# A change to a kernel

A Trainium2 kernel in raw Bass. Each change is traced through the code before it is run; then its result is given, and at the end why.

## The inputs

From the reference program:

~~~python
kernel_name = 'mk_xattn_ffn_d1_seqx_r4_f78b94'
~~~

The reference program's inputs, by name, type and shape:

~~~text
x: float32 [4, 512, 256]
ctx_1024: float32 [4, 1024, 256]
mask_BxS2_ik0: int32 [4, 1024]
L0_xattn_w_q: float32 [256, 256]
L0_xattn_w_k: float32 [256, 256]
L0_xattn_w_v: float32 [256, 256]
L0_xattn_w_o: float32 [256, 256]
L0_ffn_ln1_weight: float32 [256]
L0_ffn_ln1_bias: float32 [256]
L0_ffn_ln2_weight: float32 [256]
L0_ffn_ln2_bias: float32 [256]
L0_ffn_qkv_weight: float32 [384, 256]
L0_ffn_proj_weight: float32 [256, 256]
L0_ffn_router_weight: float32 [8, 256]
L0_ffn_moe_w1: float32 [8, 256, 512]
L0_ffn_moe_w2: float32 [8, 512, 256]
~~~

## The kernel

This version passes the check below. Parts that the changes do not touch are left out, as marked.

~~~python
import numpy as np
import collections
import concourse.bass as bass
from concourse import mybir
from contextlib import ExitStack
F32 = mybir.dt.float32
F32R = mybir.dt.float32r
BF16 = mybir.dt.bfloat16
I32 = mybir.dt.int32
U32 = mybir.dt.uint32
ALU = mybir.AluOpType
ACT = mybir.ActivationFunctionType
AX = mybir.AxisListType
P = 128
B, SQ, SK, D = 4, 512, 1024, 256
H, DK = 16, 16
KC = D // P
QT, KT = SQ // P, SK // P
NT = B * QT
EPS = 1e-5
MASKED = -10000.0
PAIRS = 4
UNITS = 2 * B
QUADS = 2 * UNITS
GROUPS = QUADS * KT
R_MASK = 3 * DK
R_MAX = R_MASK + 1
R_ALL = R_MAX + 2
HALF = 64
def lead(quad):
    return 3 + 0.25 * max(quad - 5, 0)
GROUP_COST = 2.3
JOB_COST = {"q": 1.4, "k": 1.4, "v": 1.4, "oP": 1.4, "xT": 1.0, "oT": 1.0, "out": 0.5}
def attention_order():
    def maxes(quad):
        return [("max", quad, hp, qt, kh) for hp in range(2) for qt in range(QT) for kh in range(2)] + [("nm", quad), ("mxt", quad)]
    before = [("rate", 0), ("xn", 0), ("w", "q"), ("c", 0, 1), ("w", "k"), ("mask", 0), ("xT", 0), ("k", 0, 1, 0), ("k", 0, 1, 1), ("rope", 0, 1), ("c", 0, 0),
              ("q", 0, 0), ("q", 0, 1), ("rope", 0, 2), ("k", 0, 0, 0), ("k", 0, 0, 1), ("rope", 0, 0), ("w", "v"), ("w", "o")]
# ... lines 39 to 58 left out
    def when(g):
        return begins[int(g)] + (g - int(g)) * lengths[int(g)]
    def place(time):
        g = next(g for g in range(GROUPS) if begins[g + 1] > time)
        return g + (time - begins[g]) / lengths[g]
    for quad in range(1, QUADS):
        first, last = when(max(8 * (quad - 1) - lead(quad - 1), 0)), when(8 * quad - lead(quad))
        todo = maxes(quad)
        timed += [(place(first + (last - first) * n / (len(todo) - 1)), j) for n, j in enumerate(todo[:-1])] + [(place(last) + 0.6, todo[-1])]
    timed.sort(key=lambda x: x[0])
    late = 1 + max(int(t) for t, j in timed if j[0] in ("max", "nm", "mxt"))
    def steps_of(g):
# ... lines 71 to 74 left out
        first, later = rest[:1], rest[1:]
        early = tops[:1] if len(tops) > 2 else []
        tops = tops[len(early):]
        steps = [("score", 4 * g)] + [("job", j) for j in early + first] + [("score", 4 * g + 1)] + [("job", j) for j in tops[:1]] + [("score", 4 * g + 2)]
        steps += [("weigh", g - 1)] * (g > 0) + [("score", 4 * g + 3)]
        for n in range(max(len(tops) - 1, len(later))):
            steps += [("job", j) for j in tops[1 + n:2 + n] + later[n:n + 1]]
        return steps
    steps = [steps_of(g) for g in range(GROUPS)]
    after = [("moments", 0), ("warm", GROUPS), ("out", QUADS - 1), ("warm", GROUPS + 1), ("oT1", B - 1), ("warm", GROUPS + 2), ("oP1", B - 1, 0), ("tile0", 0), ("oP1", B - 1, 1)]
    after += [("root0", 0), ("again0", 0), ("root0", 1), ("rates0", 0)]
    order = before + [j for now in steps for what, j in now if what in ("job", "finish")] + after
    index = {j: n for n, j in enumerate(order)}
    assert len(index) == len(order)
    for b in range(1, B):
        assert index[("xT", b)] < index[("out", 4 * (b - 1))]
        assert b < 2 or index[("oT", b - 2)] < index[("xn", b)] and index[("oP", b - 2, 1)] < index[("xT", b)]
        assert index[("q", b, 1)] < index.get(("oT", b - 1), len(order))
        assert all(index[("v", b - 1, g, 1)] < index[("c", b, g)] for g in range(2))
    return order, index, before, steps, after
WARM = {GROUPS: 3, GROUPS + 1: 3, GROUPS + 2: 8}
FILL = 684
FILL_AT = range(5, 62)
def cross_attention(nc, ctx, io, xt, wide, narrow, values, ident, mv1, rates, split_dram, list_dram):
    order, index, before, group_steps, after = attention_order()
    def sb(name, shape, dt=F32):
        return ctx.enter_context(nc.sbuf_tensor(name, shape, dt))
    def sem(name):
        return ctx.enter_context(nc.semaphore(name))
# ... lines 104 to 129 left out
    NP = 8
# ... lines 131 to 140 left out
    q_dram = nc.dram_tensor("q_pieces", [B, 3, 2, P, SQ], F32, kind="Internal").ap()
    k_dram = nc.dram_tensor("k_pieces", [B, R_MAX, H, SK], F32, kind="Internal").ap()
# ... lines 143 to 159 left out
    BY_DVE = {("rope", 0, 2), ("rope", 0, 0)}
    def turned_by_dve(j):
        return ("rope", j[1], 2 if j[0] == "q" else j[2]) in BY_DVE
    def on_pe(j):
        return j[0] in ("xT", "q", "k", "v", "max", "mxt", "out", "oT", "oT0", "oT1", "oP", "oP0", "oP1", "warm")
    def on_act(j):
        return j[0] in ("w", "xT", "v", "mxt", "oT", "oT0", "oT1", "root0") or (j[0] in ("q", "k") and not turned_by_dve(j))
    def lo_by_pool(j):
        return j[0] == "c" and j[1] > 0 or j in (("w", "v"), ("w", "o"))
    def on_dve(j):
        return j[0] in ("xn", "xT", "max", "nm", "out", "oT", "oT0", "oT1", "oP", "oP1", "moments", "tile0", "again0", "rates0") or j in (("c", 0, 0), ("c", 0, 1)) or j in BY_DVE or (j[0] in ("q", "k") and turned_by_dve(j)) or (j[0] == "w" and not lo_by_pool(j))
    def on_pool(j):
        return lo_by_pool(j) or (j[0] == "rope" and j not in BY_DVE)
    def counted(mine):
        n, out = 0, {}
        for j in order:
            if mine(j):
                n += 1
                out[j] = n
        return out
    pe_no, act_no, dve_no, pool_no = counted(on_pe), counted(on_act), counted(on_dve), counted(on_pool)
    def in_ring(j):
        return j[0] in ("q", "k", "v", "mxt", "score")
    ring = [j for j in before if in_ring(j)]
    for now in group_steps:
        ring += [("score", j) if what == "score" else j for what, j in now if what == "score" or what in ("begin", "job") and in_ring(j)]
    ring_no = {j: n for n, j in enumerate(ring)}
    wide_slot, wide_before, held = {}, {}, None
    for j in order:
        if j[0] == "pair" or on_pe(j) and not in_ring(j):
            if j[0] == "oP1":
                wide_slot[j], wide_before[j] = held, None
                continue
            n = len(wide_slot) % 2 if held is None else 1 - held
            wide_slot[j] = n
            wide_before[j] = next((i for i in reversed(list(wide_slot)[:-1]) if wide_slot[i] == n), None)
            if j[0] == "oP0":
                held = n
    def by_pe(j):
        return pe_done, pe_no[j]
    def by_act(j):
        return act_done, act_no[j]
    def by_dve(j):
        return dve_done, dve_no[j]
    def by_pool(j):
        return pool_done, pool_no[j]
    def by_splitter(j):
        return by_pool(j) if lo_by_pool(j) else by_dve(j)
    def by_turner(j):
        return by_dve(j) if j in BY_DVE else by_pool(j)
    def turned(j):
        return {"oT0": slice(0, 1), "oT1": slice(1, KC)}.get(j[0], slice(0, KC))
    def slot_of(j):
        return narrow[ring_no[j] % 3][:, :] if in_ring(j) else wide[wide_slot[j]]
    def emptied(j):
        if j[0] == "score":
            return exp_done, j[1] + 1
        if j[0] == "pair":
            return exp_done, 4 * j[1] + 2
        return by_act(j) if in_ring(j) and not (j[0] in ("q", "k") and turned_by_dve(j)) else by_dve(j)
    def slot_emptied(j):
        if in_ring(j):
            return emptied(ring[ring_no[j] - 3]) if ring_no[j] >= 3 else None
        return emptied(wide_before[j]) if wide_before[j] and wide_before[j][0] != "warm" else None
    def score_bank(n):
        return wide[wide_slot["pair", n // 4]][:, n % 4, :] if ("pair", n // 4) in wide_slot and n % 4 < 2 else narrow[ring_no["score", n] % 3][:, :]
    def last_before(j, kinds):
        return next((i for i in reversed(order[:index[j]]) if i[0] in kinds), None)
    blocks = [j for j in order if j[0] == "rope"]
    in_sets = [j for j in blocks if j != ("rope", 0, 2)]
    def set_of(b, part):
        return 2 if (b, part) == (0, 2) else in_sets.index(("rope", b, part)) % 2
    def sets_stored(j):
        i = set_of(*j[1:])
        return turned_out[i], 48 * (1 if i == 2 else in_sets.index(j) // 2 + 1)
    def set_before(j):
        return in_sets[in_sets.index(j) - 2] if j in in_sets[2:] else None
    c_blocks = [(j[1], j[2]) for j in order if j[0] == "c" and j[1:] != (0, 0)]
    k_blocks = [j for j in blocks if j[2] < 2]
    def kept(j):
        n = k_blocks.index(j)
        return keep_in[n % 2], 16 * (n // 2 + 1)
    block = ctx.enter_context(nc.Block())
    @block.sync
    def _(sp):
        def load_x(b):
            sp.dma_start(xt[:, QT * b:QT * b + QT, :],
                         io["x"][SQ * b:SQ * b + SQ, :].rearrange("(t p) d -> p t d", p=P)).then_inc(x_in[b], 16)
        def load_context(b, g):
            n = c_blocks.index((b, g))
            if n > 0:
                sp.wait_ge(*by_splitter(("c", *c_blocks[n - 1])))
            sp.dma_start(craw[:, :, :], io["ctxT"][:, SK * b + 512 * g:SK * b + 512 * g + 512].rearrange("(k p) t -> p k t", p=P)).then_inc(c_in, 16)
        def load_keep(b, g):
            n = k_blocks.index(("rope", b, g))
            if n >= 2:
                sp.wait_ge(*by_turner(k_blocks[n - 2]))
            sp.dma_start(keep[n % 2][:, :].bitcast(I32), io["mask"].rearrange("(b k) p -> b (k p)", b=B)[b:b + 1, 512 * g:512 * g + 512].to_broadcast([P, 512])).then_inc(keep_in[n % 2], 16)
        def store_turned(b, part):
            sp.wait_ge(*by_turner(("rope", b, part)))
            i = set_of(b, part)
            for n, src in enumerate((turn_a, turn_a, turn_b) if part == 2 else (turn_a, turn_b, turn_a)):
                if part == 2:
                    dst = q_dram[b, n].rearrange("e p t -> p e t")
                else:
                    dst = k_dram[b, DK * n:DK * n + DK, :, 512 * part:512 * part + 512].rearrange("(e d) h t -> (d h) e t", e=2)
                sp.dma_start(dst, src[i][:, :, :]).then_inc(turned_out[i], 16)
        def stored(b, part):
            sp.wait_ge(*sets_stored(("rope", b, part)))
        def landed(u, heads):
            return quad_in if u == 0 and heads.start == 0 else stack_in[u % 3]
        def freed(u):
            if u >= 3:
                sp.wait_ge(score_ready, 64 * (u - 2))
        def load_queries(u, heads=slice(0, PAIRS)):
            b, c = divmod(u, 2)
            freed(u)
            stored(b, 2)
            q = q_dram[b].rearrange("a e (d c i h) t -> c i (a e d) h t", c=2, i=2, h=PAIRS)[c]
            for i in range(2):
                sp.dma_start(qst[u % 3][HALF * i:HALF * i + R_MASK, heads, :].bitcast(F32), q[i][:, heads, :]).then_inc(landed(u, heads), 16)
        def load_keys(u, heads=slice(0, PAIRS), parts=(0, 1)):
            b, c = divmod(u, 2)
            freed(u)
            for part in parts:
                stored(b, part)
            if c == 0:
                sp.wait_ge(shut_out[b], 16)
            tokens = slice(512 * parts[0], 512 * parts[-1] + 512)
            k = k_dram[b].rearrange("r (c i h) t -> c i r h t", c=2, i=2)[c]
            for i in range(2):
                sp.dma_start(kst[u % 3][HALF * i:HALF * i + R_MAX, heads, tokens].bitcast(F32), k[i][:, heads, tokens]).then_inc(landed(u, heads), 16)
        def load_table(half):
            sp.dma_start(tab[:, half, :, :], io["tab"][:, half]).then_inc(tab_in[half], 16)
        def load_max_rows(quad):
            u, h = quad // 2, 2 * (quad % 2)
            sp.wait_ge(*by_act(("mxt", quad)))
            for i in range(2):
                r = HALF * i
                sp.dma_start(qst[u % 3][r + R_MAX:r + R_ALL, h:h + 2, :].rearrange("a h t -> a (h t)").bitcast(F32),
                             mxp[4 * i:4 * i + 4, :]).then_inc(maxrow_in[quad % 2], 16)
# ... lines 301 to 358 left out
    def turn(engine, step, settle, b, part):
# ... lines 360 to 362 left out
        cos, sin = (tab[:, part % 2, n, :].unsqueeze(1).to_broadcast([P, 2, 512]) for n in range(2))
        if part < 2 and not taken:
            n = k_blocks.index(("rope", b, part))
            step(engine.tensor_scalar(keep[n % 2][:, :], keep[n % 2][:, :].bitcast(I32), 0.0, 0.0, ALU.is_equal, ALU.is_equal))
            settle()
            step(engine.tensor_tensor(a[:, :, :], a[:, :, :], keep[n % 2][:, :].unsqueeze(1).to_broadcast([P, 2, 512]), ALU.mult))
            settle()
        if part < 2 or not taken:
            step(engine.tensor_tensor(z[:, :, :], a[:, :, :], cos, ALU.mult))
            settle()
# ... lines 373 to 380 left out
    def lower(engine, lo, raw, hi):
        return engine.tensor_tensor(lo[:, :, :], raw[:, :, :], hi[:, :, :].bitcast(F32), ALU.subtract)
    @block.gpsimd
    def _(pool):
        steps = [0]
        def step(ins):
            steps[0] += 1
            ins.then_inc(pool_step, 1)
        def settle():
            pool.wait_ge(pool_step, steps[0])
# ... lines 391 to 400 left out
        for j in order:
            if not on_pool(j):
                continue
            if j[0] == "c":
# ... lines 405 to 426 left out
        def fetch(n):
            src, chunks, cols, _ = pieces[n]
            if n >= 3:
                pool.wait_ge(split_out[n % 3], 32 * (n // 3))
            dst = raws[n % 3][:, :, :].rearrange("p a b -> p (a b)")[:, 0:chunks * cols].rearrange("p (k n) -> p k n", k=chunks)
            pool.dma_start(dst, src.rearrange("(k p) n -> p k n", p=P)).then_inc(split_in[n % 3], 16)
        fetch(0)
        fetch(1)
        for n in range(len(pieces)):
            _, chunks, cols, dst = pieces[n]
            raw, hi = (t[n % 3][:, :, :].rearrange("p a b -> p (a b)")[:, 0:chunks * cols] for t in (raws, his))
# ... lines 438 to 443 left out
            pool.dma_start(dst[1], raw).then_inc(split_out[n % 3], 16)
            if n + 2 < len(pieces):
                fetch(n + 2)
        for i in range(3):
            pool.wait_ge(split_out[i], 32 * len(range(i, len(pieces), 3)))
    @block.scalar
    def _(act):
        def load_weight(w):
            act.dma_start(wraw[w], io["w" + w].rearrange("(k p) n -> p k n", p=P)).then_inc(w_in[w], 16)
# ... lines 453 to 457 left out
        def fill(i):
            a, z = FILL * i, min(FILL * i + FILL, ROWS // P * WIDE)
            act.dma_start(list_dram.rearrange("(p a) c -> p (a c)", p=P)[:, a:z].bitcast(F32),
                          io["w1"].rearrange("e d f -> (e d f)").rearrange("(p n) -> p n", p=P)[:, 0:z - a]).then_inc(filled, 16)
        def job(j):
            kind = j[0]
            if kind == "rate":
                tiles = slice(0, QT) if j[1] == 0 else slice(QT, NT)
                act.wait_ge(var_set, j[1] + 1)
                nc.scalar.activation(std[:, tiles], varc[:, tiles], ACT.Sqrt).then_inc(std_set, 1)
            if not on_act(j):
                return
            if kind == "root0":
# ... lines 471 to 479 left out
            if kind in ("xT", "oT", "oT0", "oT1"):
                before_it = last_before(j, ("q", "oP"))
                if before_it is not None:
                    act.wait_ge(*by_pe(before_it))
                dst, src = xT_hi[:, turned(j), :], slot[:, turned(j), :]
# ... lines 485 to 504 left out
        def exponential(n):
            act.wait_ge(score_ready, n + 1)
            if n >= NP:
                act.wait_ge(pv_done, (n - NP) // 4 + 1)
            nc.scalar.activation(probs[:, n % NP, :], score_bank(n), ACT.Exp, scale=DK ** -0.5).then_inc(exp_done, 1)
        def take_out(quad):
            act.wait_ge(pv_done, 8 * (quad + 1))
            if quad >= 1:
                act.wait_ge(*by_pe(("out", quad - 1)))
            nc.scalar.activation(outT[:, :], values[:, :], ACT.Copy).then_inc(outT_set, 1)
# ... lines 515 to 522 left out
        for g, now in enumerate(group_steps):
            if g in FILL_AT:
                fill(FILL_AT.index(g))
            for what, j in now:
                if what == "score":
                    exponential(j)
                elif what == "weigh" and j % 8 == 7:
                    take_out(j // 8)
                elif what == "job" and j[0] == "pair":
                    exponential(4 * g)
                    exponential(4 * g + 1)
# ... lines 534 to 537 left out
        for j in after:
            job(j)
        act.wait_ge(filled, 16 * len(FILL_AT))
    @block.vector
    def _(dve):
        steps = [0]
        def step(ins):
            steps[0] += 1
            ins.then_inc(dve_step, 1)
        def settle():
            dve.wait_ge(dve_step, steps[0])
# ... lines 549 to 562 left out
        def masks():
            dve.wait_ge(mask_in, 16)
            nc.vector.tensor_scalar(mask_s[:, :], mask_i[:, :], 0.0, MASKED * DK ** 0.5, ALU.is_equal, ALU.mult).then_inc(mask_set, 1)
        nc.vector.memset(values[:, :], 0.0).then_inc(values_prepared, 1)
        for j in order:
# ... lines 568 to 571 left out
            if kind == "mask":
                masks()
                continue
            if not on_dve(j):
                continue
            if on_pe(j):
# ... lines 578 to 644 left out
            elif kind == "out":
                b, first = j[1] // 4, 64 * (j[1] % 4)
                if b > 0 and first == 0:
                    dve.wait_ge(*by_pe(("oT", b - 1)))
                if first == 0 and b + 1 < B:
                    dve.wait_ge(*by_pe(("xT", b + 1)))
                if j[1] > 0:
# ... lines 652 to 693 left out
    def _(pe):
        pe.wait_ge(ident_in, 16)
        def product(out, left, right, part=None):
            passes = [(a, c, k) for a, c in ((0, 0), (0, 1), (1, 0)) for k in range(KC)]
            for n, (a, c, k) in enumerate(passes):
                if part is None or n // KC in part:
                    last = nc.tensor.matmul(out, left(a, k), right(c, k), start=n == 0, stop=n == len(passes) - 1)
            return last
        def weight(w, cols=slice(0, D)):
            return lambda a, k: (w_hi, w_lo)[a][w][:, k, cols]
        def transposed(cols):
            return lambda a, k: (xT_hi, xT_lo)[a][:, k, cols]
        def context(g, cols):
            return lambda a, k: (c_hi, c_lo)[a][g][:, k, cols]
        def project_inputs(j):
            kind = j[0]
            if kind == "q" and j[2] == 0:
                pe.wait_ge(*by_dve(("xT", j[1])))
                pe.wait_ge(*by_splitter(("w", "q")))
            elif kind == "k" and j[3] == 0:
                pe.wait_ge(*by_splitter(("c", j[1], j[2])))
                pe.wait_ge(*by_splitter(("w", "k")))
            elif kind == "v" and j[1:] == (0, 0, 0):
                pe.wait_ge(*by_splitter(("w", "v")))
            elif kind == "oP":
# ... lines 719 to 743 left out
        def begin(j):
            if slot_emptied(j):
                pe.wait_ge(*slot_emptied(j))
            project_inputs(j)
            project(j, (0,))
        def finish(j):
            project(j, (1,)).then_inc(pe_done, 1)
        def pair(g):
            if slot_emptied(("pair", g)):
                pe.wait_ge(*slot_emptied(("pair", g)))
            score(4 * g)
            score(4 * g + 1)
        def job(j):
            if j[0] == "pair":
                pair(j[1])
            if not on_pe(j):
                return
            kind = j[0]
# ... lines 762 to 772 left out
            elif kind == "max":
                quad, hp, qt, kh = j[1:]
                u, h = quad // 2, 2 * (quad % 2) + hp
                if (quad, hp, qt, kh) == (0, 0, 0, 0):
                    pe.wait_ge(quad_in, 96)
                if (hp, qt, kh) == (0, 0, 0) and (quad % 2 == 0 and quad > 0 or quad == 1):
                    pe.wait_ge(stack_in[u % 3], 64 * (u // 3 + 1))
                for i in (1, 0):
                    r = HALF * i
                    last = nc.tensor.matmul(slot[:, i, :], qst[u % 3][r:r + R_MAX, h, P * qt:P * qt + P],
                                            kst[u % 3][r:r + R_MAX, h, 512 * kh:512 * kh + 512], start=True, stop=True)
            elif kind == "mxt":
                pe.wait_ge(*by_dve(("nm", j[1])))
                for qt in range(QT):
                    last = nc.tensor.transpose(slot[0:8, P * qt:P * qt + P],
                                               mh[j[1] % 2][:, qt, :, :, :].rearrange("p i l h -> p (i l h)").bitcast(F32), ident[:, :])
            elif kind == "warm":
                for i in range(WARM.get(j[1], 1)):
                    last = nc.tensor.matmul(slot[:, 0, 0:P], ident[:, :], ident[:, :], start=True, stop=True)
            elif kind == "out":
                pe.wait_ge(outT_set, j[1] + 1)
                for qt in range(QT):
                    last = nc.tensor.transpose(slot[:, 0, P * qt:P * qt + P], outT[:, P * qt:P * qt + P], ident[:, :])
            elif kind in ("oP0", "oP1"):
                project_inputs(j)
                k = int(kind[2])
                for t in range(QT) if k == 0 else range(2 * j[2], 2 * j[2] + 2):
                    for n, (a, c) in enumerate(((0, 0), (0, 1), (1, 0))):
                        last = nc.tensor.matmul(slot[:, t // 2, D * (t % 2):D * (t % 2) + D], (xT_hi, xT_lo)[a][:, k, P * t:P * t + P], (w_hi, w_lo)[c]["o"][:, k, :],
                                                start=(k, n, t % 2) == (0, 0, 0), stop=(k, n, t % 2) == (1, 2, 1))
            elif kind in ("oT", "oT0", "oT1"):
                pe.wait_ge(*by_dve(("out", 4 * j[1] + (1 if kind == "oT0" else 3))))
                for k in range(KC)[turned(j)]:
                    for t in range(QT):
                        last = nc.tensor.transpose(slot[:, k, P * t:P * t + P], attn[:, t, P * k:P * k + P], ident[:, :])
            last.then_inc(pe_done, 1)
        def score(n):
            g, hq = divmod(n, 4)
            u, quad, kt = g // 16, g // 8, g % 8
            h, r = 2 * (quad % 2) + hq // 2, HALF * (hq % 2)
            if kt == 0 and hq == 0:
                pe.wait_ge(maxrow_in[quad % 2], 32 * (quad // 2 + 1))
            if ("score", n) in ring_no and slot_emptied(("score", n)):
                pe.wait_ge(*slot_emptied(("score", n)))
            nc.tensor.matmul(score_bank(n), kst[u % 3][r:r + R_ALL, h, P * kt:P * kt + P],
                             qst[u % 3][r:r + R_ALL, h, :], start=True, stop=True).then_inc(score_ready, 1)
        def weigh(g):
            b, kt = g // 32, g % 8
            pe.wait_ge(exp_done, 4 * g + 4)
            if g == 0:
                pe.wait_ge(values_prepared, 3)
            if g % 32 == 0:
                pe.wait_ge(*by_act(("v", b, 1, 1)))
            if kt == 0 and g > 0:
                pe.wait_ge(outT_set, g // 8)
            for hq in range(4):
                h = 4 * (g // 8 % 4) + hq
                last = nc.tensor.matmul(values[32 * hq:32 * hq + DK + 1, :], vaug[b % 2][:, kt, h, :], probs[:, (4 * g + hq) % NP, :],
                                        start=kt == 0, stop=kt == KT - 1)
            last.then_inc(pv_done, 1)
        for j in before:
            job(j)
        for now in group_steps:
            for what, j in now:
                if what == "score":
                    score(j)
                elif what == "weigh":
                    weigh(j)
                elif what == "begin":
                    begin(j)
                elif what == "finish":
                    finish(j)
                else:
                    job(j)
        weigh(GROUPS - 1)
        for j in after:
            job(j)
E_, F, EH = 8, 512, 4
FC = F // P
REP = H // EH
QKV = D + 2 * EH * DK
LEAST = -3.4028234663852886e38
TOKENS = B * SQ
TILES = 2 * TOKENS // P + E_ - 1
ROWS = (E_ - 1) * TOKENS + TILES * P
WIDE = D + 2
FAR = 1 << 24
EAGER = 0
def second_block_order():
    work = {"moments": ("DVE", 1.8), "firstd": ("DVE", 0.7), "root": ("ACT", 0.9), "again": ("DVE", 0.8), "rates": ("DVE", 0.8), "first": ("ACT", 2.1), "T": ("PE", 0.6), "Thi": ("ACT", 1.4),
            "Tlo": ("DVE", 0.7), "qkv": ("PE", 1.2), "qkvout": ("ACT", 0.5), "score": ("DVE", 0.0, 1.5, 2.0, 2.5), "top": ("DVE", 0.95), "exps": ("ACT", 0.9), "shares": ("DVE", 1.45), "v0": ("ACT", 0.42),
            "mix": ("DVE", 0.0, 0.7, 1.0, 1.25), "ao": ("PE", 0.4, 0.8, 1.2, 1.6), "Ahi": ("ACT", 0.55), "Alo": ("DVE", 0.7), "keep": ("ACT", 2.1), "proj": ("PE", 0.9), "hadd": ("DVE", 0.7), "res": ("POOL", 1.4),
            "stats": ("DVE", 2.7), "rn": ("DVE", 0.45), "n2": ("ACT", 2.1), "twin": ("ACT", 1.05), "ids": ("DVE", 0.2), "T2": ("PE", 0.6), "full2": ("ACT", 0.8), "router": ("PE", 1.3),
            "gates": ("DVE", 2.7), "rexp": ("ACT", 0.9), "rank": ("PE", 0.8), "place": ("DVE", 1.8), "scatter": ("POOL", 10.3)}
    needs = {("firstd", 0): [], ("moments", 0): [], ("root", 0, 0): [("moments", 0)], ("again", 0): [("root", 0, 0)], ("root", 0, 1): [("again", 0)], ("rates", 0): [("root", 0, 1)]}
    def add(item, *after):
        needs[item] = [i for i in after if i[1] >= 0]
    for j in range(QT):
        add(("first", j), ("rates", 0 if j > 0 else -1), ("T", j - 1, KC - 1))
        add(("keep", j), ("rates", 0 if j > 0 else -1), ("res", j - 2), ("n2", j - 2), ("qkvout", j, B - 1))
        for k in range(KC):
            add(("T", j, k), ("first", j), ("firstd", j if j == 0 else -1), ("Thi", j - 1, k) if j < 2 else ("Thi", j, 0) if k else ("Thi", j - 1, KC - 1))
            add(("Thi", j, k), ("T", j, k), ("qkv", j - 1, B - 1), ("Tlo", j - 1, k))
            add(("Tlo", j, k), ("Thi", j, k))
            add(("Ahi", j, k), ("ao", j, B - 1), ("proj", j - 1, B - 1))
            add(("Alo", j, k), ("Ahi", j, k))
            add(("T2", j, k), ("n2", j), (("Thi", j, 1) if j == QT - 1 else ("full2", j, 0)) if k else ("full2", j - 1, KC - 1) if j > 0 else ("Thi", 1, 1))
            add(("full2", j, k), ("T2", j, k), ("router", j - 1))
        for s in range(B):
            add(("qkv", j, s), ("Tlo", j, KC - 1), ("qkvout", j - (s < 2), (s + 2) % B))
            add(("qkvout", j, s), ("qkv", j, s), ("mix", j - 2, B - 1), ("v0", j - 2))
            if s > 0:
                add(("score", j, s), ("qkvout", j, s), ("qkvout", j, s - 1), ("ao", j - 1, s))
                add(("mix", j, s), ("shares", j), ("mix", j, s - 1) if s > 1 else ("mix", -1, s))
            add(("ao", j, s), ("mix", j, s) if s > 0 else ("v0", j), ("Alo", j - 1, KC - 1))
            add(("proj", j, s), ("Alo", j, KC - 1), ("hadd", j, 0) if s > 1 else ("hadd", j - 1, 1))
        for half in range(2):
            add(("hadd", j, half), ("proj", j, 2 * half + 1), ("keep", j))
        add(("v0", j), ("qkvout", j, 0), ("ao", j - 1, 0))
        add(("top", j), *(("score", j, s) for s in range(1, B)))
        add(("exps", j), ("top", j))
        add(("shares", j), ("exps", j))
        add(("res", j), ("hadd", j, 1), ("hadd", j, 0))
        add(("stats", j), ("hadd", j, 1), ("hadd", j, 0), ("rn", j - 1))
        add(("root", j, 2), ("stats", j))
        add(("rn", j), ("root", j, 2), ("n2", j - 1))
        add(("n2", j), ("rn", j), ("scatter", j - 2))
        add(("twin", j), ("n2", j))
        add(("ids", j), ("scatter", j - 2))
        add(("router", j), ("full2", j, 0), ("full2", j, KC - 1), ("place", j - 1))
        add(("gates", j), ("router", j), ("place", j - 1))
        add(("rexp", j), ("gates", j))
        add(("rank", j), ("gates", j))
        add(("place", j), ("rank", j), ("rexp", j), ("ids", j))
        add(("scatter", j), ("place", j), ("twin", j), ("scatter", j - 1))
    def cost_of(i):
        costs = work[i[0]][1:]
        return costs[i[2]] if len(costs) > 1 else costs[0]
    users = collections.defaultdict(list)
    for i in needs:
        for n in needs[i]:
            users[n].append(i)
    to_end = {}
    while len(to_end) < len(needs):
        for i in needs:
            if all(u in to_end for u in users[i]):
                to_end[i] = cost_of(i) + max([to_end[u] + 0.25 for u in users[i]], default=0)
    free, ended, order = collections.Counter(), {}, []
    while len(ended) < len(needs):
        ready = [i for i in needs if i not in ended and all(n in ended for n in needs[i])]
        def begin(i):
            return max([free[work[i[0]][0]]] + [ended[n] + 0.25 for n in needs[i]])
        item = min(ready, key=lambda i: begin(i) - EAGER * to_end[i])
        engine, cost = work[item[0]][0], cost_of(item)
        free[engine] = ended[item] = begin(item) + cost
        order.append((begin_of(ended, item, cost), item))
    return [item for _, item in sorted(order, key=lambda x: x[0])]
def begin_of(ended, item, cost):
    return ended[item] - cost
def second_block(nc, ctx, io, xt, wide, narrow, values, w1, w2, split_dram, ident, lncol, mv1, rates, list_dram, out, table, keep, far, y_first, y_in):
    order = second_block_order()
    index = {item: n for n, item in enumerate(order)}
    (w1_hi, w1_lo), (w2_hi, w2_lo) = w1, w2
    def sb(name, shape, dt=F32):
        return ctx.enter_context(nc.sbuf_tensor(name, shape, dt))
    def sem(name):
        return ctx.enter_context(nc.semaphore(name))
    router, tiny = sb("router", [P, KC, E_]), sb("tiny2", [P, 3 * QT + 2])
    qkvw_hi = w2_hi[:, E_ - 1, :, :].rearrange("p f d -> p (f d)")[:, 0:KC * QKV].rearrange("p (k n) -> p k n", k=KC)
    qkvw_lo = w2_lo[:, E_ - 1, :, :].rearrange("p f d -> p (f d)")[:, 0:KC * QKV].rearrange("p (k n) -> p k n", k=KC)
    projw_hi, projw_lo = w2_hi[:, E_ - 2, 0:KC, :], w2_lo[:, E_ - 2, 0:KC, :]
    below, every = sb("below", [P, P], BF16), sb("every", [P, P], BF16)
    iota = sb("iota", [P, E_])
    steps39, upto = sb("steps39", [P, TILES]), sb("upto", [P, E_, E_])
    lane, turns = sb("lane", [P, 1]), sb("turns", [P, TILES])
    var1, std1 = sb("var1", [P, QT - 1, B]), sb("std1", [P, QT - 1, B])
    rate1, rate2, shift1, shift2 = rates
    stats = sb("stats2", [P, B, 6])
    mv = sb("mv2", [P, B, 2])
    varc, std, rstd, shift = (sb(n, [P, B]) for n in ("varc2", "std2", "rstd2", "shift2c"))
    hs = [sb(f"h{i}", [P, B, D]) for i in range(2)]
    norm = sb("norm", [P, B, D])
    lists = [sb(f"lists{i}", [P, 2, B, WIDE]) for i in range(2)]
    full, full2 = sb("full", [P, KC, 512]), sb("full2", [P, KC, 512])
    yT_hi, yT_lo = w1_hi[:, E_ - 2, :, :], w1_lo[:, E_ - 2, :, :]
    aT_hi, aT_lo = w1_hi[:, E_ - 1, :, :], w1_lo[:, E_ - 1, :, :]
    qkvs = [sb(f"qkv{i}", [P, B, QKV]) for i in range(2)]
    SLOT = (0, 1, 3, 6)
    prod = sb("prod", [P, 10, D])
    stats1 = sb("stats1", [P, QT, 6])
    sc, share = sb("sc", [P, B, B, H]), sb("share", [P, B - 1, B, H])
    top, den = sb("top", [P, B - 1, H]), sb("den", [P, B - 1, H])
    logits = sb("logits", [P, B, E_ + 2])
    inv, gsum = sb("inv", [P, B]), sb("gsum", [P, B])
    best = sb("best", [P, B, 8])
    which = sb("which", [P, B, 8], U32)
    chosen, both = sb("chosen", [P, 2, B, E_]), sb("both", [P, B, E_], BF16)
    base = [sb(f"base{i}", [P, E_]) for i in range(2)]
    pos, posf = sb("pos", [P, B, E_]), sb("posf", [P, 2, B])
    rows_to = sb("rows_to", [P, QT, 2, B], U32)
    tokid = sb("tokid", [P, QT, 2, B], U32)
    many = sb("many", [P, E_])
    tiles_i, tiles_f, ends = sb("tiles_i", [P, E_], I32), sb("tiles_f", [P, E_]), sb("ends", [P, E_])
    before, farther, shorter = (prod[:, i:i + 2, :].rearrange("p s d -> p (s d)")[:, 0:TILES * (E_ - 1)].rearrange("p (n e) -> p n e", e=E_ - 1) for i in (0, 2, 4))
    stride, fewer = sb("stride", [P, E_ - 1]), sb("fewer", [P, E_ - 1])
    found, past = prod[:, 6, 0:3 * TILES].rearrange("p (r n) -> p r n", r=3), prod[:, 7, 0:TILES]
    T_bank, T2_bank = narrow[0:2]
    qkv_banks = [wide[0][:, i, 0:QKV] for i in range(2)]
    ao_banks = [wide[1][:, i, :] for i in range(2)]
    proj_bank = narrow[2]
    router_bank, rank_bank, total_bank = values[:, 0:B * E_], values[:, B * E_:2 * B * E_], values[:, 2 * B * E_:2 * B * E_ + E_]
    xv = xt[:, :, :].rearrange("p (s t) d -> p s t d", s=B)
    pe_done, act_done, dve_done = sem("pe_done2"), sem("act_done2"), sem("dve_done2")
    dve_step = sem("dve_step2")
    first_in, const_in, router_in, small_in = sem("lncol_in"), sem("const_in2"), sem("router_in"), [sem("wqkv_in"), sem("wproj_in")]
    expert_in, x_out = sem("expert_in"), sem("x_out")
    sum_out = [sem(f"sum_out{j}") for j in range(QT)]
    scattered = [sem(f"scattered{j}") for j in range(QT)]
    table_set = sem("table_set")
    ON_PE = ("T", "qkv", "ao", "proj", "T2", "router", "rank")
    ON_ACT = ("root", "first", "Thi", "qkvout", "exps", "v0", "Ahi", "keep", "n2", "twin", "full2", "rexp")
    ON_DVE = ("moments", "again", "rates", "Tlo", "score", "top", "shares", "mix", "Alo", "hadd", "stats", "rn", "gates", "place", "ids", "firstd")
    def counted(kinds):
        n, out = 0, {}
        for item in order:
            if item[0] in kinds:
                n += 1
                out[item] = n
        return out
    pe_no, act_no, dve_no = counted(ON_PE), counted(ON_ACT), counted(ON_DVE)
    def by_pe(*item):
        return pe_done, pe_no[item]
    def by_act(*item):
        return act_done, act_no[item]
    def by_dve(*item):
        return dve_done, dve_no[item]
    def group_rows(j, tokens, a):
        return qkvs[j % 2][:, tokens, a:a + EH * DK].unsqueeze(2)
    def keys(j, s):
        return group_rows(j, slice(0, s + 1), D).to_broadcast([P, s + 1, REP, EH * DK])
    def values_of(j, tokens):
        return group_rows(j, tokens, D + EH * DK)
    def first_bank(j, k):
        return T2_bank if j < 2 and k == 1 else T_bank
    def turned_bank(j, k):
        return T_bank if (j, k) == (QT - 1, 1) else T2_bank
    def by_turn(a):
        return a.rearrange("p t (r e) -> p t r e", r=REP)
# ... lines 1021 to 1023 left out
        def load_expert(e):
            for i, (hi, lo) in enumerate((w1, w2)):
                for n, dst in enumerate((hi, lo)):
                    sp.dma_start(dst[:, e, :, :].rearrange("p k n -> p (k n)").bitcast(F32), split_dram[("w1", "w2")[i]][e][n]).then_inc(expert_in, 16)
# ... lines 1028 to 1072 left out
    def _(act):
        tabled = [item for item in order if item[0] in ("root", "exps", "rexp")]
        def load_table_for_next(item):
            if tabled.index(item) + 1 < len(tabled):
                comes = tabled[tabled.index(item) + 1][0]
                if (comes == "root") != (item[0] == "root"):
                    nc.scalar.activation(tiny[:, tabled.index(item):tabled.index(item) + 1], ident[:, 0:1], ACT.Sqrt if comes == "root" else ACT.Exp)
        for item in order:
            kind = item[0]
            if kind == "root":
                j, r = item[1:]
                act.wait_ge(*by_dve(("moments", "again", "stats")[r], j))
# ... lines 1085 to 1163 left out
    def _(dve):
        steps = [0]
        def step(ins):
            steps[0] += 1
            ins.then_inc(dve_step, 1)
        def settle():
            dve.wait_ge(dve_step, steps[0])
        def per_tile(a, n):
            return a.unsqueeze(2).to_broadcast([P, B, n])
        def over_tiles(a):
            return a.unsqueeze(1).to_broadcast([P, B, E_])
        def over_keys(a):
            return a.unsqueeze(2).to_broadcast([P, B - 1, B, H])
# ... lines 1177 to 1179 left out
        for item in order:
            kind = item[0]
            if kind not in ON_DVE:
                continue
            if own > 0:
# ... lines 1185 to 1197 left out
            elif kind == "again":
                dve.wait_ge(*by_act("root", item[1], 0))
                step(nc.vector.reciprocal(rate1[:, 1:, :], std1[:, :, :]))
                settle()
# ... lines 1202 to 1206 left out
            elif kind == "rates":
                dve.wait_ge(*by_act("root", item[1], 1))
                step(nc.vector.reciprocal(rate2[:, 1:, :], std1[:, :, :]))
                step(nc.vector.scalar_tensor_tensor(out=shift1[:, 1:, :], in0=mv1[:, 1:, :, 0], scalar=-1.0, in1=rate1[:, 1:, :], op0=ALU.mult, op1=ALU.mult))
# ... lines 1211 to 1263 left out
            elif kind == "rn":
                j = item[1]
                dve.wait_ge(*by_act("root", j, 2))
                if j > 0:
                    dve.wait_ge(*by_act("n2", j - 1))
# ... lines 1269 to 1359 left out
    def _(pe):
        def product(dst, hi, lo, cols, w_hi, w_lo):
            for i, (a, w) in enumerate(((hi, w_hi), (hi, w_lo), (lo, w_hi))):
                for k in range(KC):
                    last = nc.tensor.matmul(dst, a[:, k, cols], w[:, k, :], start=(i, k) == (0, 0), stop=(i, k) == (2, KC - 1))
            return last
        def token_tile(s):
            return slice(P * s, P * s + P)
        def keep_clock(bank, products):
            for i in range(products):
                nc.tensor.matmul(bank[:, 0:P], ident[:, :], ident[:, :], start=True, stop=True)
        for item in order:
            kind = item[0]
            if kind not in ON_PE:
                continue
            j = item[1]
            if kind in ("T", "T2"):
                k = item[2]
                bank = first_bank(j, k) if kind == "T" else turned_bank(j, k)
                if kind == "T2" and (j, k) == (QT - 1, 1):
                    pe.wait_ge(*by_act("Thi", j, 1))
                elif kind == "T2" and (j, k) == (0, 0):
                    pe.wait_ge(*by_act("Thi", 1, 1))
                elif kind == "T" and j < 2:
                    if j > 0:
                        pe.wait_ge(*by_act("Thi", j - 1, k))
# ... lines 1386 to 1388 left out
                pe.wait_ge(*by_act("first" if kind == "T" else "n2", j))
                if kind == "T" and j == 0:
                    pe.wait_ge(*by_dve("firstd", 0))
                for s in range(B):
# ... lines 1393 to 1441 left out
EARLY = 2
WARM_END, WARM_LANDED, WARM_FIRST = 45, 12, 8
WARM = {("T", 0, 0): 22, ("qkv", 0, 0): 10, ("qkv", 1, 0): 8}
SLOTS = 8
LANES = 4
PIECES = 6
def experts_block(nc, ctx, wide, narrow, values, w1, w2, ident, lncol, list_dram, out, table, keep, far, y_first, y_in):
    (w1_hi, w1_lo), (w2_hi, w2_lo) = w1, w2
    def sb(name, shape, dt=F32):
        return ctx.enter_context(nc.sbuf_tensor(name, shape, dt))
    def sem(name):
        return ctx.enter_context(nc.semaphore(name))
# ... lines 1454 to 1468 left out
    def rows(n):
        return y_first[:, n, :] if n < EARLY else y_rest[:, n - EARLY, :]
    def add_of(n):
        return landed[n % LANES], 16 * (n // LANES + 1)
    block = ctx.enter_context(nc.Block())
    @block.sync
    def _(sp):
        for n in range(EARLY, TILES):
            start = sp.value_load(table[0:1, 1, n:n + 1], min_val=0, max_val=ROWS - P)
            if n >= SLOTS:
                sp.wait_ge(y_in[n % SLOTS], 16 * (n // SLOTS))
            sp.dma_start(rows(n).bitcast(U32), list_dram[bass.ds(start, P), :]).then_inc(y_in[n % SLOTS], 16)
        for n in range(TILES - LANES, TILES):
            sp.wait_ge(*add_of(n))
# ... lines 1483 to 1498 left out
        def split_y(n):
            act.wait_ge(y_turned, n + 1)
            if n >= 2:
                act.wait_ge(up_done, n - 1)
            for k in range(KC):
                affine = {"scale": lncol[:, 2, k:k + 1], "bias": lncol[:, 3, k:k + 1]}
                nc.scalar.activation(yT[n % 2][:, k, :], y_banks[n % 2][:, k, :], ACT.Identity, **affine)
                last = nc.scalar.activation(yT_hi[n % 2][:, k, :], y_banks[n % 2][:, k, :], ACT.Identity, **affine)
            last.then_inc(y_hi_set, 1)
        def gelu(n):
            act.wait_ge(up_done, n + 1)
            if n >= 2:
                act.wait_ge(h_turned, n - 1)
            nc.scalar.activation(act_out[n % 2][:, :], up_banks[n % 2], ACT.Gelu_apprx_tanh).then_inc(gelu_set, 1)
        def split_h(n):
            act.wait_ge(h_turned, n + 1)
            if n >= 2:
                act.wait_ge(down_done, n - 1)
            nc.scalar.activation(hT_hi[n % 2][:, :, :], h_banks[n % 2], ACT.Copy).then_inc(h_hi_set, 1)
# ... lines 1518 to 1528 left out
        def mask(n):
            dve.wait_ge(y_in[n % SLOTS], 16 * (n // SLOTS + 1))
            nc.vector.tensor_tensor(rows(n).bitcast(I32), rows(n).bitcast(I32), keep[:, n:n + 1].to_broadcast([P, WIDE]), ALU.bitwise_and).then_inc(kept, 1)
            dve.wait_ge(kept, n + 1)
            nc.vector.tensor_tensor(token[:, n:n + 1], rows(n)[:, D:D + 1].bitcast(U32), far[:, n:n + 1], ALU.bitwise_or).then_inc(token_set, 1)
        def split_y(n):
            dve.wait_ge(y_hi_set, n + 1)
            nc.vector.tensor_tensor(yT_lo[n % 2][:, :, :], yT[n % 2][:, :, :], yT_hi[n % 2][:, :, :].bitcast(F32), ALU.subtract).then_inc(y_lo_set, 1)
        def split_h(n):
            dve.wait_ge(h_hi_set, n + 1)
            nc.vector.tensor_tensor(hT_lo[n % 2][:, :, :], h_banks[n % 2], hT_hi[n % 2][:, :, :].bitcast(F32), ALU.subtract).then_inc(h_lo_set, 1)
        def weigh(n):
            dve.wait_ge(down_done, n + 1)
            dve.wait_ge(token_set, n + 1)
            if n >= PIECES:
                dve.wait_ge(*add_of(n - PIECES))
            nc.vector.tensor_scalar(res[n % PIECES][:, :], down_banks[n % 2], rows(n)[:, D + 1:D + 2], None, ALU.mult).then_inc(res_set, 1)
# ... lines 1546 to 1561 left out
        def turn_y(n):
            pe.wait_ge(kept, n + 1)
            if n >= 2:
                pe.wait_ge(y_lo_set, n - 1)
            for k in range(KC):
                last = nc.tensor.transpose(y_banks[n % 2][:, k, :], rows(n)[:, P * k:P * k + P], ident[:, :])
            last.then_inc(y_turned, 1)
        def load(n):
            return pe.value_load(table[0:1, 0, n:n + 1], min_val=0, max_val=E_ - 1)
        def up(n, e):
            pe.wait_ge(y_lo_set, n + 1)
            if n >= 2:
                pe.wait_ge(gelu_set, n - 1)
            for i, (a, w) in enumerate(((yT_hi, w1_hi), (yT_hi, w1_lo), (yT_lo, w1_hi))):
                for k in range(KC):
                    last = nc.tensor.matmul(up_banks[n % 2], a[n % 2][:, k, :], w[:, bass.ds(e, 1), k, :].rearrange("p e n -> p (e n)"),
                                            start=(i, k) == (0, 0), stop=(i, k) == (2, KC - 1))
            last.then_inc(up_done, 1)
        def turn_h(n):
            pe.wait_ge(gelu_set, n + 1)
            if n >= 2:
                pe.wait_ge(h_lo_set, n - 1)
            for f in range(FC):
                last = nc.tensor.transpose(h_banks[n % 2][:, f, :], act_out[n % 2][:, P * f:P * f + P], ident[:, :])
            last.then_inc(h_turned, 1)
        def down(n, e):
            pe.wait_ge(h_lo_set, n + 1)
            if n >= 2:
                pe.wait_ge(res_set, n - 1)
            for i, (a, w) in enumerate(((hT_hi, w2_hi), (hT_hi, w2_lo), (hT_lo, w2_hi))):
                for f in range(FC):
                    last = nc.tensor.matmul(down_banks[n % 2], a[n % 2][:, f, :], w[:, bass.ds(e, 1), f, :].rearrange("p e n -> p (e n)"),
                                            start=(i, f) == (0, 0), stop=(i, f) == (2, FC - 1))
            last.then_inc(down_done, 1)
# ... lines 1596 to 1608 left out
def tables():
# ... lines 1610 to 1618 left out
    return {"tab": np.ascontiguousarray(turn), "ident": np.eye(P, dtype=np.float32), "iota": np.tile(experts, (P, 1)),
            "region": np.tile(TOKENS * experts, (P, 1)), "below": np.where(rows[:, None] < rows[None, :], one, np.uint16(0)),
            "every": np.full((P, P), one), "tokid": np.ascontiguousarray(tokid), "steps39": np.tile(np.arange(TILES, dtype=np.float32), (P, 1)), "lane": rows[:, None], "turns": np.tile(16.0 * ((np.arange(TILES, dtype=np.float32) - 1) // LANES), (P, 1)).astype(np.float32),
            "upto": np.tile((experts[None, :, None] >= experts[None, None, :]).astype(np.float32), (P, 1, 1))}
def program(nc, io, out):
    with ExitStack() as ctx:
        xt = ctx.enter_context(nc.sbuf_tensor("xt", [P, NT, D], F32))
        wide = [ctx.enter_context(nc.psum_tensor(f"wide{i}", [P, 2, 512], F32)) for i in range(2)]
        narrow = [ctx.enter_context(nc.psum_tensor(f"narrow{i}", [P, 512], F32)) for i in range(3)]
        values = ctx.enter_context(nc.psum_tensor("values", [P, 512], F32))
        ident = ctx.enter_context(nc.sbuf_tensor("ident", [P, P], F32))
        mv1 = ctx.enter_context(nc.sbuf_tensor("mv1", [P, QT, B, 2], F32))
        rates = [ctx.enter_context(nc.sbuf_tensor(n, [P, QT, B], F32)) for n in ("rate1", "rate2", "shift1", "shift2")]
        split_dram = {n: [nc.dram_tensor(f"{n}_{half}", [P, size], F32, kind="Internal").ap() for half in ("hi", "lo")] for n, size in (("wqkv", KC * QKV), ("wproj", KC * D))}
        for n in ("w1", "w2"):
            split_dram[n] = [[nc.dram_tensor(f"{n}_{half}{e}", [P, KC * F], F32, kind="Internal").ap() for half in ("hi", "lo")] for e in range(E_)]
        list_dram = nc.dram_tensor("list_rows", [ROWS, WIDE], U32, kind="Internal").ap()
        with ExitStack() as part:
            cross_attention(nc, part, io, xt, wide, narrow, values, ident, mv1, rates, split_dram, list_dram)
        w1 = [ctx.enter_context(nc.sbuf_tensor(f"w1_{n}", [P, E_, KC, F], F32R)) for n in ("hi", "lo")]
        w2 = [ctx.enter_context(nc.sbuf_tensor(f"w2_{n}", [P, E_, FC, D], F32R)) for n in ("hi", "lo")]
        table = ctx.enter_context(nc.sbuf_tensor("table", [1, 3, TILES], I32))
        keep = ctx.enter_context(nc.sbuf_tensor("keep", [P, TILES], I32))
        far = ctx.enter_context(nc.sbuf_tensor("far", [P, TILES], U32))
        y_first = ctx.enter_context(nc.sbuf_tensor("y_first", [P, EARLY, WIDE], F32))
        y_in = [ctx.enter_context(nc.semaphore(f"y_in{i}")) for i in range(SLOTS)]
        lncol = ctx.enter_context(nc.sbuf_tensor("lncol", [P, 4, KC], F32))
# ... lines 1646 to 1649 left out
def kernel(**inputs):
# ... lines 1651 to 1653 left out
    T = np.ascontiguousarray
# ... lines 1655 to 1670 left out
    io = {n: nc.dram_tensor("in_" + n, v.shape, mybir.dt.from_np(v.dtype), kind="ExternalInput").ap() for n, v in arrays.items()}
    out = nc.dram_tensor("out", (B * SQ, D), F32, kind="ExternalOutput").ap()
# ... lines 1673 to 1676 left out
~~~

## The check

Each version is built for the chip and then run in the instruction-level simulator with its race detector on. The run must end, and the outputs must be finite and agree with the reference within bounds. A version can fail by a data race, a semaphore race, a deadlock, NaN or inf, wrong values, a read of memory that it has not written, or a refusal by the build. The simulator fills memory that was never written with NaN and refuses most reads of bytes that still belong to an earlier tile. The race detector takes semaphore waits and drains, with what follows from them, as order. Queue order serves between TensorE's matmuls and transposes, except in the row-tile case below; on another engine it does not order a compute instruction's write after an earlier compute instruction's read, whatever the distance. It also counts as data races, when nothing orders them, two engines on one PSUM bank and 32-partition quadrant, reads included; two matmuls from different row tiles of one tiling mode into one bank and quadrant; and two Pool instructions in which different Q7 cores both read or both write the same 16 partitions, the cores being counted from each operand's start partition. A wait on an engine's compute instruction covers its earlier compute instructions. Most reads of SBUF or PSUM bytes last written under another tensor's name are refused, padding included.

## Change 1, to the kernel above

~~~diff
--- before.py
+++ after.py
@@ -857,7 +857,7 @@
 ROWS = (E_ - 1) * TOKENS + TILES * P
 WIDE = D + 2
 FAR = 1 << 24
-EAGER = 0
+EAGER = 0.02
 def second_block_order():
     work = {"moments": ("DVE", 1.8), "firstd": ("DVE", 0.7), "root": ("ACT", 0.9), "again": ("DVE", 0.8), "rates": ("DVE", 0.8), "first": ("ACT", 2.1), "T": ("PE", 0.6), "Thi": ("ACT", 1.4),
             "Tlo": ("DVE", 0.7), "qkv": ("PE", 1.2), "qkvout": ("ACT", 0.5), "score": ("DVE", 0.0, 1.5, 2.0, 2.5), "top": ("DVE", 0.95), "exps": ("ACT", 0.9), "shares": ("DVE", 1.45), "v0": ("ACT", 0.42),
~~~

### Trace

1. The diff has one hunk: `EAGER = 0` becomes `EAGER = 0.02`. It is read only in `min(ready, key=lambda i: begin(i) - EAGER * to_end[i])`. It touches the order of every item in the second block, hence the counts `pe_no`, `act_no` and `dve_no`, and the use of `T_bank`, `T2_bank`, `yT_hi`, `yT_lo` and the later buffers. No shape or allocation moves.

2. Can the new order break a listed dependency? An item is ready only when its `needs` have ended, and it begins at least 0.25 after each of them. On one engine, `free` makes begins monotone. Sorting by begin therefore keeps every listed edge, and all engines walk one common topological order. The waits whose edges are listed cannot form a cycle.

3. The remaining risk is an order that `needs` never lists but that a count wait assumes. Consider `add(("qkv", j, s), ("Tlo", j, KC - 1), ...)`. It names only k = 1, yet `product` reads `a[:, k, cols]` for k = 0 and 1 of both hi and lo. Safety for k = 0 depends on Tlo(j,0) preceding Tlo(j,1) on DVE. Does any edge force that for j = 0? T(0,0) and T(0,1) both need first(0) and firstd(0), because the `Thi` entries at j-1 = -1 are dropped. Thi(0,k) needs T(0,k), and Tlo(0,k) needs Thi(0,k). Nothing joins the two chains in k order.

4. With EAGER 0, the two T items tie in begin, and `min` takes the first in insertion order, k = 0. With 0.02 the tie is decided by `to_end`.
 From Thi(0,0) the users are Tlo(0,0) and T(1,0). Both routes lead to Thi(1,0), at prefix costs 1.65 + 0.95 = 2.6 and 1.65 + 0.85 = 2.5.
 From Thi(0,1), the route through Tlo(0,1) and qkv(0,3) reaches the same Thi(1,0), since Thi(1,k) needs qkv(0,B-1). Its prefix is 1.65 + 0.95 + 1.45 = 4.05.
 So the k = 1 chain is strictly longer, whatever follows. T(0,1) gets the smaller key and goes first.

5. The times by hand: first(0) ends at 2.1. If firstd(0) runs before moments(0), both T items can begin at 2.35; otherwise they still tie, later. T(0,1) takes 2.35 to 2.95 and T(0,0) takes 2.95 to 3.55. moments(0) ends at 2.5, so root(0,0) takes ACT from 2.75 to 3.65. Thi(0,1) then begins at 3.65, while Thi(0,0) could begin only at 3.8. Thi(0,1) ends at 5.05 and Tlo(0,1) runs 5.3 to 6.0. qkv(0,0) may begin at 6.25. Thi(0,0) begins at 5.05 or later and ends at 6.45 or later, so Tlo(0,0) begins at 6.7 at the earliest. Thus qkv(0,0) is placed before Tlo(0,0).

6. Could another listed edge hold qkv(0,0) back? Its other need is `("qkvout", j - (s < 2), (s + 2) % B)`, which is j = -1 here and is dropped. The PE wait for qkv is in left-out lines. The printed needs entry gives Tlo(0,1), and `by_dve` turns that into a count. That count now excludes Tlo(0,0). A hidden wait on both halves would close this; none is printed.

7. What does such a wait cover? Tlo(0,1) follows Thi(0,1) on ACT. The wait gives no order after Thi(0,0) or Tlo(0,0), which come later on ACT and DVE. `yT_hi[:, 0]` and `yT_lo[:, 0]` are therefore written by ACT and DVE while PE may read them. The Trainium skill's overview says engines run in parallel and synchronise only through semaphores. If the read comes first, the bytes are also unwritten under the name `w1_hi` or `w1_lo`. The same unordered pair yields a race or a stale read depending on timing.

8. Are the banks also disturbed? `first_bank(0,1)` is `T2_bank` and `first_bank(0,0)` is `T_bank`, so swapping them at j = 0 creates no overlap there. T(1,k) waits on Thi(0,k) by name, and its bank matches k, so it is closed. T2(0,0) waits on Thi(1,1), the reader of the same `T2_bank`, which also holds.

9. Other k-pairs have the same form: `proj` needs only `("Alo", j, KC - 1)`. Ahi(j,0) and Ahi(j,1) both become ready after ao(j,3), and Alo(j,1) alone feeds proj, so a second inversion is likely. `router` lists both `full2` halves in its needs.

10. Forecast: the inversion at j = 0 follows from printed edges and costs, and it leaves qkv(0,0) unordered against the k = 0 writes. A data race is the likeliest first report. A refused read of unwritten bytes is the close alternative if PE reaches the operand first. A deadlock is unlikely by step 2.

Verdict before the run: it fails with a data race (chance of passing: 9 in 100).

### Result

The version failed with a data race.

~~~text
RaceCondition: Single-core race (core 0)
READ(w1_hi) without proper synchronization with prior op WRITE(w1_hi) which is Activation instruction #670, but this READ is only synchronized with Activation instructions through #666.
Prior Instruction I-6909 : ACT Activation out=[dt.float32r@w1_hi_set+6144:[[8192, 128], [1, 512]]] in=[dt.float32@narrow0_set:[[512, 128], [1, 512]], dt.float32@lncol_set+2:[[8, 128], [1, 1]], dt.float32@lncol_set:[[8, 128], [1, 1]], 0] func=ActivationFunctionType.Identity  update:S[act_done2]++1
Current Instruction I-7694 :  PE Matmult wait:S[wqkv_in]>=32 out=[dt.float32@wide0_set:[[1024, 128], [1, 384]]] in=[dt.float32r@w2_hi_set+7168:[[8192, 128], [1, 384]], dt.float32r@w1_hi_set+6144:[[8192, 128], [1, 128]]] start_tensor_calc=True stop_tensor_calc=False tile_size=(128, 128) tile_position=(0, 0) 
~~~

## Trying a fix

Steps 3 to 7 found it. The PE `qkv` product, I-7694, reads `w1_hi` at 6144, `yT_hi` for k = 0. `Thi` wrote it as Activation #670; PE is synchronized only through #666. Repair: place sibling items in index order, which also covers `Alo`, `qkv`, `qkvout`, `ao` and `proj`.

~~~diff
--- before.py
+++ after.py
@@ -920,5 +920,8 @@
     free, ended, order = collections.Counter(), {}, []
     while len(ended) < len(needs):
-        ready = [i for i in needs if i not in ended and all(n in ended for n in needs[i])]
+        def in_turn(i):
+            earlier = (i[0], i[1], i[2] - 1) if len(i) == 3 else None
+            return earlier not in needs or earlier in ended
+        ready = [i for i in needs if i not in ended and in_turn(i) and all(n in ended for n in needs[i])]
         def begin(i):
             return max([free[work[i[0]][0]]] + [ended[n] + 0.25 for n in needs[i]])
~~~

`EAGER` stays 0.02, but `Thi` and `Tlo` for k = 0 now precede k = 1, so the wait on the last half covers both. Siblings share an engine and `free` keeps their begins rising, so no cycle or count changes arise. The risk is another order between different kinds of item that left-out waits assume, such as a warm product's bank or a Pool buffer. All printed edges checked hold, which makes passing likelier. Chance of passing: 75 in 100.

The patched version passed the check.

The pass confirms that index order closes the race; it was not run on a chip. The patch cures the fault and leaves `EAGER` at 0.02. It gives up the freedom to take k = 1 first, and it also holds `score` and `root` items in order, where no run showed a need. "No ... count changes" is false: `counted` numbers items from `order`, which the patch moves, so the counts change with it. The risk about warm products and Pool buffers was a guess at left-out lines.

## Why change 1 failed

A wait for a count covers the items placed up to it, and no sibling placed later. That rule comes from the code, where `counted` numbers each engine's items in `order`, and from the check's statement that a wait on an engine's compute instruction covers its earlier compute instructions. Before the change no edge protected the k = 0 half: `min` broke the tie by insertion order. On a chip the same hazard is real, since the skill's overview makes unsynchronised engine access a hazard, so a chip could multiply stale `yT_hi` (not run).

The trace in hindsight. The forecast was right. Steps 3 to 7 decided it: the missing k = 0 edge, 4.05 against 2.6 and 2.5 for the chains, and qkv(0,0) placed before Tlo(0,0). These hold when recounted. Step 5 left open whether `firstd` leads `moments`, but the answer does not matter: with `moments` first, Thi(0,1) still begins first, at 3.6, and qkv(0,0) may begin at 6.2 against 6.65 for Tlo(0,0). The result settles race against refused read, and shows that no left-out wait covered the k = 0 half, the doubt of step 6. Step 9's second inversion, the Ahi/Alo pair before `proj`, was not shown by the failing run; the patched version excludes it, since its filter also orders `Ahi` and `Alo` by k.

To carry over. When a list scheduler's priority changes, check each count wait that names one of several items it must cover: find the edge that orders the others before it, and if there is none, recompute which one now goes first.
